# A change to a kernel

A Trainium2 kernel in Tile. Each change is traced through the code before it is run; then its result is given, and at the end why.

## The inputs

From the reference program:

~~~python
kernel_name = 'mk_gnn_resnorm_d2_gnn_r8_6a76eb'
~~~

The reference program's inputs, by name, type and shape:

~~~text
x: float32 [6250, 128]
src: int32 [100000]
dst: int32 [100000]
edge_attr_64: float32 [100000, 64]
L0_gnn_W_edge: float32 [64, 128]
L0_gnn_W_ne: float32 [256, 128]
L0_gnn_b_ne: float32 [128]
L0_gnn_W_self: float32 [128, 128]
L0_gnn_b_self: float32 [128]
L1_gnn_w_l: float32 [128, 128]
L1_gnn_b_l: float32 [128]
L1_gnn_w_r: float32 [128, 128]
L1_gnn_b_r: float32 [128]
L1_gnn_att: float32 [4, 32]
L1_gnn_bias: float32 [128]
L1_gnn_ln_w: float32 [128]
L1_gnn_ln_b: float32 [128]
~~~

## The kernel

This version passes the check below. Parts that the changes do not touch are left out, as marked.

~~~python
import itertools
from contextlib import ExitStack
import concourse.bass as bass
import concourse.tile as tile
from concourse import mybir
from concourse.masks import make_identity
from concourse._compat import with_exitstack
F32 = mybir.dt.float32
F32R = mybir.dt.float32r
I32 = mybir.dt.int32
AF = mybir.ActivationFunctionType
OP = mybir.AluOpType
AX = mybir.AxisListType
SP = mybir.EngineType.SP
P = 128
N = 6250
E = 100000
D = 128
DE = 64
H, C = 4, 32
SLOPE = 0.2
EPS = 1e-5
NB = -(-N // P)
NP = NB * P
TAIL = N - (NB - 1) * P
BG = 7
NG = NB // BG
G = 4
CH = 16
T = 784
NR = NP + P
HW = C + 1
BIG = 1e30
W = 96
GN = T // G
S = G * P
LAG = 2
def least(g):
    return N * (max(g - LAG, 0) / GN) ** 2
# ... lines 40 to 48 stand in the diff
TR = 112
LAST = E - (P - 1) * T
K0 = G
K1 = 3 * G
RA, RB = 2, 4
W0 = D + 1
# ... lines 55 to 58 left out
def gnn_resnorm(
    ctx: ExitStack,
    tc: tile.TileContext,
    x, src, dst, ea, w_edge, w_ne, b_ne, w_self, b_self,
    w_l, b_l, w_r, b_r, att, bias, ln_w, ln_b, out,
):
    nc = tc.nc
    PSUM = bass.MemoryType.PSUM
    const = ctx.enter_context(tc.tile_pool(name="const", bufs=1))
    dram = ctx.enter_context(tc.tile_pool(name="dram", bufs=1, space=bass.MemoryType.DRAM))
    xw_t = dram.tile([NP, D], F32, name="xw_t")
# ... lines 70 to 162 stand in the diff
        return t.unsqueeze(2).to_broadcast([t.shape[0], t.shape[1], n])
    def moments(pool, y):
        n = y.shape[1]
        st = pool.tile([P, n, nc.vector.BN_STATS_DIM], F32, name=f"ln_st{n}")
        mv = pool.tile([P, n, nc.vector.BN_AGGR_DIM], F32, name=f"ln_mv{n}")
        for b in range(n):
# ... lines 169 to 171 left out
        nc.vector.tensor_scalar(rs, mv[:, :, 1], EPS, None, op0=OP.add)
        nc.scalar.activation(rs, rs, AF.Sqrt)
        return mv, rs
    def normed(pool, y, z, mv, rs, act=False):
        n = y.shape[1]
        nc.vector.reciprocal(rs, rs)
        if act:
            nm = pool.tile([P, n], F32, name=f"ln_nm{n}")
            nc.vector.scalar_tensor_tensor(nm, mv[:, :, 0], -1.0, rs, op0=OP.mult, op1=OP.mult)
            for b in range(n):
                nc.scalar.activation(z[:, b, :], y[:, b, :], AF.Identity, bias=nm[:, b:b + 1], scale=rs[:, b:b + 1])
            return
# ... lines 184 to 205 stand in the diff
            b0 = g * BG
            if g < NG - 1:
                nc.sync.dma_start(xb, x[b0 * P:(b0 + BG) * P, :].rearrange("(b p) d -> p b d", p=P))
            else:
                nc.vector.memset(xb[:, BG - 1, :], 0.0)
# ... lines 211 to 220 stand in the diff
                nc.tensor.transpose(p[:, 2 * D:3 * D], XB[g][:, i, :], ident)
                xT = turned[b] = pool.tile([P, D], F32, name="nT", bufs=4)
                nc.scalar.copy(xT, p[:, 2 * D:3 * D])
            if b < lag:
                continue
            b -= lag
            g, i = divmod(b, BG)
            if i == 0:
                xw[g] = pool.tile([P, BG, D], F32, name="xw", bufs=2)
            p = banks.pop(b)
            nc.tensor.matmul(p[:, 0:2 * D], turned.pop(b), w_xs, start=True, stop=True)
            nc.vector.tensor_add(xw[g][:, i, :], p[:, 0:D], b_xs[:, 0:D])
            nc.vector.tensor_add(x1[:, b, :], p[:, D:2 * D], b_xs[:, D:])
            if i == BG - 1:
                b0 = g * BG
                nc.vector.tensor_add(x1[:, b0:b0 + BG, :], x1[:, b0:b0 + BG, :], XB.pop(g))
                nc.sync.dma_start(blocks(xw_t, 0, D, g), xw.pop(g))
                if g + 3 < NG:
                    load(g + 3)
    def first_output(pool, b0, s):
        n = s.shape[1]
# ... lines 242 to 246 left out
        nc.vector.tensor_tensor(y, s[:, :, 0:D], spread(rc, D), op=OP.mult)
        nc.vector.tensor_add(y, y, x1[:, bs, :])
        return y, *moments(pool, y)
    def turn(b, bank):
        nc.tensor.transpose(bank[:, 2 * D:3 * D], x1[:, b, :], ident)
    def times_lr(pool, bank):
        xT = pool.tile([P, D], F32, name="xT")
        nc.scalar.copy(xT, bank[:, 2 * D:3 * D])
        nc.tensor.matmul(bank[:, 0:2 * D], xT, w_lr, start=True, stop=True)
    def second_input(pool, banks, b0, r):
        n = r.shape[1]
        bs = slice(b0, b0 + n)
        for b in range(n):
            nc.vector.tensor_add(xl[:, b0 + b, :], banks[b][:, 0:D], b_lr[:, 0:D])
            nc.vector.tensor_add(r[:, b, 0:D], banks[b][:, D:2 * D], b_lr[:, D:])
        y = pool.tile([P, n, D], F32, name=f"y{n}")
        nc.vector.tensor_add(y, xl[:, bs, :], r[:, :, 0:D])
        nc.vector.scalar_tensor_tensor(y, y, SLOPE, y, op0=OP.mult, op1=OP.max)
        nc.vector.tensor_tensor(y, y, over(att_b, n), op=OP.mult)
        nc.vector.tensor_reduce(lself[:, bs, :], y.rearrange("p b (h c) -> p b h c", h=H), AX.X, OP.add)
    def ready(pool, b0, n, lnw_r=lnw_b):
        bs = slice(b0, b0 + n)
        st = pool.tile([P, n, nc.vector.BN_STATS_DIM], F32, name=f"rd_st{n}")
        for b in range(n):
            nc.vector.bn_stats(st[:, b, :], xl[:, b0 + b, :])
            nc.vector.bn_aggr(stat[:, b0 + b, :], st[:, b, :])
        nc.vector.tensor_tensor(xl[:, bs, :], xl[:, bs, :], over(lnw_r, n), op=OP.mult)
    def gather(to, table, index, t):
# ... lines 275 to 280 stand in the diff
            keep = ctx.enter_context(tc.tile_pool(name="near", bufs=1))
# ... lines 282 to 330 stand in the diff
            with tc.tile_pool(name="e0", bufs=3) as pool, tc.tile_pool(name="e0p", bufs=2, space=PSUM) as ps, \
                    tc.tile_pool(name="e0q", bufs=1, space=PSUM) as ps1, tc.manual_schedule():
                msgs = []
                for i in range(3):
                    m = pool.tile([P, G, 2, W0], F32R, name=f"msg{i}", bufs=1)
                    nc.vector.memset(m[:, :, 0, D:].bitcast(F32), 1.0)
# ... lines 337 to 343 stand in the diff
                    full = min(t0 + CH, E // P)
                    if full < t0 + CH:
                        nc.vector.memset(f[:, full - t0:, :], 0.0)
                    nc.sync.dma_start(f[:, 0:full - t0, :],
# ... lines 348 to 359 stand in the diff
                        nc.tensor.transpose(pt[:, g % 2, i, :], EF[c][:, o + 2 * i:o + 2 * i + 2, :], ident)
                def copy_edges(g):
                    FT[g] = pool.tile([P, G // 2, P], F32, name="fT")
                    nc.scalar.copy(FT[g], pt[:, g % 2])
                def turn_sources(g):
                    PX[g] = ps.tile([P, G, D], F32, name="ph", bufs=3)
                    for j in range(G):
                        nc.tensor.transpose(PX[g][:, j, :], XG[g][:, j, :], ident)
                def copy_sources(g):
                    XS[g] = pool.tile([P, G, D], F32, name="xs", bufs=2)
                    nc.scalar.copy(XS[g], PX.pop(g))
                def project(g):
                    ph = PH[g] = ps.tile([P, G, D], F32, name="ph", bufs=3)
                    fT = FT.pop(g)
                    for i in range(G // 2):
                        nc.tensor.matmul(ph[:, 2 * i:2 * i + 2, :], fT[:, i, :], wc, start=i == 0 or g >= RAW,
                                         stop=g >= RAW, skip_group_check=g < RAW)
                    if g < RAW:
                        xs = XS.pop(g)
                        for j in range(G):
                            nc.tensor.matmul(ph[:, j, :], xs[:, j, :], w_xs[:, 0:D], start=False, stop=j == G - 1,
                                             skip_group_check=True)
                def add_sources(g):
                    nc.vector.tensor_add(PH[g], PH[g], over(b_xs[:, 0:D], G) if g < RAW else XG[g])
                    XG.pop(g)
                def upper(g):
                    nc.scalar.activation(msgs[g % 3][:, :, 0, 0:D], PH[g], AF.Relu)
                def lower(g):
                    msg = msgs[g % 3]
                    nc.vector.scalar_tensor_tensor(msg[:, :, 1, 0:D], PH.pop(g), 0.0,
                                                   msg[:, :, 0, 0:D].bitcast(F32), op0=OP.max, op1=OP.subtract)
                def sum_up(g):
                    pa = PA[g] = ps.tile([W, 2, W0], F32, name="pa")
# ... lines 393 to 398 left out
                def window(g):
                    WIN[g] = pool.tile([W, W0], F32, name="win", bufs=4)
# ... lines 401 to 404 left out
                def rows_of(t, b0, n):
                    return t[b0 * P:(b0 + n) * P, :].rearrange("(b p) d -> p b d", p=P)
                SUMS, ROWS, NORM, BANK = {}, {}, {}, {}
                def f_load(b0, n):
                    SUMS[b0] = pool.tile([P, n, W0], F32, name=f"s{n}")
                    nc.sync.dma_start(SUMS[b0], rows_of(sum_t, b0, n))
                def f_mean(b0, n):
                    NORM[b0] = first_output(pool, b0, SUMS.pop(b0))
                def f_norm(b0, n):
                    y, mv, rs = NORM.pop(b0)
                    normed(pool, y, x1[:, b0:b0 + n, :], mv, rs)
                def f_turn(b0, n):
                    BANK[b0] = [ps1.tile([P, 3 * D], F32, name="pw") if n == 1 else
                                ps.tile([P, G * D], F32, name="ph", bufs=3) for _ in range(n)]
                    for i, p in enumerate(BANK[b0]):
# ... lines 420 to 426 left out
                def f_store(b0, n):
                    nc.sync.dma_start(rows_of(xl_t, b0, n), xl[:, b0:b0 + n, :])
                    nc.sync.dma_start(rows_of(xr_t, b0, n), ROWS.pop(b0))
                BEFORE = 4
                last = sum(c == GN - 1 for c in FINAL)
                steps = {}
                for b in range(NB - last):
                    for i, f in ((1, f_load), (3, f_mean), (4, f_norm), (5, f_turn), (6, f_times), (7, f_rows),
                                 (8, f_store)):
                        steps.setdefault(FINAL[b] + BEFORE + i, []).append((f, b, 1))
                for i, f in enumerate((f_load, f_mean, f_norm, f_turn, f_times, f_rows, f_store)):
                    steps.setdefault(GN + BEFORE + (0 if i == 0 else 7 + i), []).append((f, NB - last, last))
                PEs, DVEs, SPs = (f_turn, f_times), (f_mean, f_norm, f_rows), (f_load, f_store)
                def block_steps(s, kinds):
# ... lines 441 to 452 stand in the diff
                    def group(i):
                        return s - i if 0 <= s - i < GN else None
                    def do(f, i):
                        if group(i) is not None:
# ... lines 457 to 464 stand in the diff
                    do(project, 0)
                    do(turn_edges, -2)
                    if group(-1) is not None and s + 1 < RAW:
                        turn_sources(s + 1)
                    do(add_sources, 1)
                    do(upper, 1)
                    if group(2) is not None:
                        OH[s - 2] = onehot(pool, s - 2, F32R)
# ... lines 473 to 479 left out
            with tc.tile_pool(name="e1", bufs=3) as pool, tc.tile_pool(name="e1m", bufs=2) as mp, \
                    tc.tile_pool(name="e1c", bufs=1) as cp, \
                    tc.tile_pool(name="e1p", bufs=2, space=PSUM) as ps, \
                    tc.tile_pool(name="e1q", bufs=1, space=PSUM) as ps1, tc.manual_schedule():
                att_c = cp.tile([P, 1], F32, name="att_c")
                nc.sync.dma_start(att_c, att.rearrange("h (c o) -> (h c) o", o=1))
                attw = {}
                for mg in sorted(set(MACROS)):
                    attw[mg] = cp.tile([P, (H + 1) * mg], F32, name=f"attw{mg}")
                    nc.vector.memset(attw[mg], 0.0)
# ... lines 490 to 502 stand in the diff
                    DS[g] = pool.tile([W, S], F32, name="ds", bufs=9)
                    nc.sync.dma_start(DS[g], bass.AP(tensor=dpad.tensor, offset=dpad.offset + 1 + g * S,
                                                     ap=[[0, W], [1, S]]))
                def onehot_t(g):
                    nc.scalar.activation(DS[g], DS[g], AF.Abs, bias=nb[0:W, g:g + 1])
                    nc.scalar.activation(DS[g], DS[g], AF.Relu, bias=ones[0:W, 0:1], scale=-1.0)
                def both(g):
                    pz = PZ[g] = ps.tile([P, S], F32, name="pz")
                    for j in range(G):
                        nc.tensor.matmul(pz[:, j * P:(j + 1) * P], XG[g][:, j, :], ident, is_transpose=True,
                                         start=j == 0, stop=False, skip_group_check=True)
                    nc.tensor.matmul(pz, XR.pop(g), DS.pop(g), start=False, stop=True, skip_group_check=True)
                def copy_both(g):
                    Z[g] = pool.tile([P, S], F32, name="z")
                    nc.scalar.copy(Z[g], PZ[g])
                def leaky(g):
                    nc.vector.scalar_tensor_tensor(Z[g], Z[g], SLOPE, PZ.pop(g), op0=OP.mult, op1=OP.max)
# ... lines 520 to 527 left out
                def logits(g):
                    m = of[g]
                    i = g - m.g0
                    if i == 0:
                        m.plg = ps.tile([m.R, S], F32, name="plg")
                    nc.tensor.matmul(m.plg, attw[m.mg][:, m.mg - i:m.mg - i + m.R], Z.pop(g), start=i == 0,
# ... lines 534 to 560 left out
                    m.pe = ps1.tile([P, S], F32, name="pw")
# ... lines 562 to 580 left out
                    m.pv = ps1.tile([P, S], F32, name="pw")
# ... lines 582 to 597 left out
                def by_edge(m, i, t):
                    m.pw = ps1.tile([P, S], F32, name="pw")
# ... lines 600 to 622 left out
                def values_w(u):
                    m = of[u]
                    V[u] = pool.tile([P, G, H, HV], F32, name="v")
# ... lines 626 to 631 left out
                def sums(u):
                    m = of[u]
                    a, v = OH.pop(u), V.pop(u)
                    pa = PA[u] = ps.tile([W, H * HV], F32, name="pa")
# ... lines 636 to 644 left out
                def keep_sums(u):
                    WIN[u] = pool.tile([W, H * HV], F32, name="win", bufs=4)
# ... lines 647 to 649 left out
                def out_load(b0, n):
                    OUTS[b0] = pool.tile([P, n, H, HV], F32, name=f"s{n}")
# ... lines 652 to 683 left out
                def planned(s, only=None, but=()):
                    for f, of_what in at.get(s, ()):
                        if f not in but and (only is None or f in only):
# ... lines 687 to 689 left out
                for k, m in enumerate(MS):
                    begin.append(max(m.g0 + m.mg + 2, begin[k - 1] + 6 if k else 0))
                    plan(max(m.g0 + 1, begin[k - 2] + 7 if k > 1 else 0), m_load, m)
                    for i, f in enumerate(M_STEPS):
                        plan(begin[k] + i, f, m)
                    for u in range(m.g0, m.g0 + m.mg):
                        s = max(begin[k] + len(M_STEPS) + 1, when.get(u - 1, 0))
                        while busy.get(s, 0) >= (1 if s < GN - 30 else 2):
# ... lines 698 to 700 left out
                        assert s - 1 - (u - AHEAD) < BUFS
                due = {}
                for u in range(GN):
                    due.setdefault(when[u], []).append(u)
                stop = max(when.values())
                for b in range(NB - last):
                    s = when[FINAL[b]] + 1
                    for i, f in ((1, out_load), (4, out_weights), (5, output)):
                        plan(s + i, f, b, 1)
                    stop = max(stop, s + 5)
                stop += 1
                for i, f in enumerate((out_load, out_weights, output)):
                    plan(when[GN - 1] + 1 if i == 0 else stop, f, NB - last, last)
                early = 7
# ... lines 715 to 726 stand in the diff
                    if s + early < GN:
                        load_rows(s + early)
                    if 0 <= s - 1 < GN:
                        copy_both(s - 1)
                    if s < GN:
                        both(s)
                    if 0 <= s - 1 < GN:
                        leaky(s - 1)
                    if 0 <= s - 2 < GN:
                        logits(s - 2)
                    if s + 1 < GN:
                        onehot_t(s + 1)
                    for u in due.get(s, ()):
                        sums(u)
                        keep_sums(u)
                    for u in due.get(s + 1, ()):
                        values_w(u)
                        values(u)
# ... lines 745 to 752 stand in the diff
            earlier = keep.tile([P, P], F32, name="earlier")
            nc.gpsimd.affine_select(out=earlier, in_=ones, pattern=[[-1, P]], compare_op=OP.is_gt, fill=0.0,
                                    base=0, channel_multiplier=1)
            spare = keep.tile([P, 1], F32, name="spare")
            nc.gpsimd.iota(spare, pattern=[[0, 1]], base=NP, channel_multiplier=1,
                           allow_small_or_imprecise_dtypes=True)
            def edges_of(name, ap, fill):
                t = keep.tile([P, T], I32, name=name)
                nc.vector.memset(t, fill)
                for p0, p1 in ((0, 112), (112, P - 1)):
                    nc.sync.dma_start(t[p0:p1], ap[p0 * T:p1 * T].rearrange("(p t) -> p t", t=T))
                nc.sync.dma_start(t[P - 1:P, 0:LAST], ap[(P - 1) * T:E].rearrange("(p t) -> p t", p=1))
                return t
            src_i = edges_of("src_j", src, 0)
            dst_i = edges_of("dst_j", dst, N)
            dst_f = keep.tile([P, T], F32, name="dst_f")
            nc.vector.tensor_copy(dst_f, dst_i)
            dst_s = keep.tile([P, T], F32, name="dst_s")
            nc.vector.tensor_scalar(dst_s, dst_f, spare, None, op0=OP.subtract)
            put_i = keep.tile([P, T], I32, name="put_i")
            with tc.tile_pool(name="z0", bufs=1) as pool:
                zero = pool.tile([P, NR // P * W0], F32, name="zero")
                nc.gpsimd.memset(zero, 0.0)
                for t in sum_t:
                    nc.scalar.dma_start(t.rearrange("(p r) d -> p (r d)", p=P), zero)
            def same(ps, pool, g):
                pd = ps.tile([P, G, P], F32, name="pd", bufs=2)
                for j in range(G):
                    t = g * G + j
                    nc.tensor.transpose(pd[:, j, :], dst_f[:, t:t + 1].to_broadcast([P, P]), ident)
                eq = pool.tile([P, G, P], F32, name="eq")
                nc.vector.tensor_tensor(eq, pd, spread(dst_f[:, g * G:(g + 1) * G], P), op=OP.is_equal)
                return eq
            with tc.tile_pool(name="f0", bufs=3) as pool, tc.tile_pool(name="f0p", bufs=2, space=PSUM) as ps:
# ... lines 787 to 791 left out
                EF, XG = {}, {}
# ... lines 793 to 800 left out
                def gather0(g):
                    XG[g] = pool.tile([P, G, D], F32, name="xg", bufs=4)
                    for j in range(G):
                        gather(XG[g][:, j, :], xw_t, src_i, g * G + j)
                assert LAST % CH == 0 and CH % G == 0 and T % CH == 0
                ahead = 2
# ... lines 807 to 810 left out
                for g in range(T // G):
# ... lines 812 to 825 left out
                    pt = ps.tile([P, G // 2, P], F32, name="pt")
# ... lines 827 to 830 left out
                    ph = ps.tile([P, G, D], F32, name="ph")
                    for a in range(G // 2):
                        nc.tensor.matmul(ph[:, 2 * a:2 * a + 2, :], fT[:, a, :], wc, start=True, stop=True)
                    xg = XG.pop(g)
# ... lines 835 to 837 left out
                    rows = pool.tile([P, G, W0], F32, name="rows")
                    for a in range(G // 2):
                        pa = ps.tile([P, 2, W0], F32, name="pa")
# ... lines 841 to 850 left out
            with tc.tile_pool(name="m1", bufs=2) as pool, tc.tile_pool(name="m1p", bufs=2, space=PSUM) as ps:
# ... lines 852 to 864 left out
                        banks.append(ps.tile([P, 3 * D], F32, name="pw", bufs=BG))
# ... lines 866 to 872 left out
            with tc.tile_pool(name="f1", bufs=3) as pool, tc.tile_pool(name="f1s", bufs=2) as pool2, \
                    tc.tile_pool(name="f1p", bufs=1, space=PSUM) as ps:
                XG, RG = {}, {}
                def gather_xl(g):
                    XG[g] = pool.tile([P, G, D], F32, name="xg", bufs=RB)
# ... lines 878 to 887 left out
                for g in range(T // G):
                    if g + RA < T // G:
                        gather_xl(g + RA)
                    xg, r = XG.pop(g), RG.pop(g)
# ... lines 892 to 901 left out
                    for j in range(G):
                        pb = ps.tile([P, H, P], F32, name="pb", bufs=4)
                        for h in range(H):
                            nc.tensor.transpose(pb[:, h, :], lg[:, j, h:h + 1].to_broadcast([P, P]), ident)
                        ml = pool2.tile([P, H, P], F32, name="ml")
                        nc.vector.tensor_tensor(ml, pb, over(pen[:, j, :], H), op=OP.add)
                        nc.vector.tensor_reduce(mx[:, j, :], ml, AX.X, OP.max)
# ... lines 909 to 915 left out
                    nc.vector.tensor_tensor(v[:, :, :, 1:], xg.rearrange("p g (h c) -> p g h c", h=H),
                                            w[:, :, 0, :].unsqueeze(3).to_broadcast([P, G, H, C]), op=OP.mult)
                    nc.scalar.copy(r[:, :, WX:WM], mx)
                    rh = r[:, :, WM:].rearrange("p g (h c) -> p g h c", h=H)
                    nc.vector.tensor_tensor(rh, rh, w[:, :, 1, :].unsqueeze(3).to_broadcast([P, G, H, HW]),
                                            op=OP.mult)
                    for a in range(G // 2):
                        pa = ps.tile([P, 2, H * HW], F32, name="pa", bufs=2)
                        for b in range(2):
                            j = 2 * a + b
                            nc.tensor.matmul(pa[:, b, :], eq[:, j, :], v[:, j].rearrange("p h c -> p (h c)"),
                                             start=True, stop=True)
                        rr = r[:, 2 * a:2 * a + 2, WM:]
                        nc.vector.tensor_add(rr, pa, rr)
                    for j in range(G):
                        t = g * G + j
                        nc.gpsimd.indirect_dma_start(
                            out=run_t[t % K1][:, :],
                            out_offset=bass.IndirectOffsetOnAxis(ap=put_i[:, t:t + 1], axis=0),
# ... lines 935 to 941 stand in the diff
                    for k in range(K1):
                        (nc.sync, nc.scalar)[k % 2].dma_start(s[:, k], blocks(run_t[k], WX, W1, g))
                    m = pool.tile([P, BG, H], F32, name="m")
                    nc.vector.tensor_tensor(m, lself[:, bs, :], s[:, 0, :, 0:H], op=OP.max)
                    for k in range(1, K1):
                        nc.vector.tensor_tensor(m, m, s[:, k, :, 0:H], op=OP.max)
# ... lines 948 to 950 left out
                    nc.vector.tensor_sub(f[:, K1], lself[:, bs, :], m)
# ... lines 952 to 954 left out
                    nc.vector.tensor_tensor(a[:, :, :, 1:], xl[:, bs, :].rearrange("p b (h c) -> p b h c", h=H),
                                            f[:, K1].unsqueeze(3).to_broadcast([P, BG, H, C]), op=OP.mult)
                    for k in range(K1):
                        sk = s[:, k, :, H:].rearrange("p b (h c) -> p b h c", h=H)
                        nc.vector.tensor_tensor(sk, sk, f[:, k].unsqueeze(3).to_broadcast([P, BG, H, HW]), op=OP.mult)
# ... lines 960 to 962 left out
                    nc.vector.tensor_tensor(xl[:, bs, :].rearrange("p b (h c) -> p b h c", h=H), a[:, :, :, 1:],
                                            rc.unsqueeze(3).to_broadcast([P, BG, H, C]), op=OP.mult)
                    ready(pool, g * BG, BG)
    n_bad = nc.values_load(flag[0:1, 0:1], min_val=0, max_val=2 * E)
# ... lines 967 to 970 left out
    with tc.tile_pool(name="n2", bufs=3) as pool, tc.tile_pool(name="n2p", bufs=1, space=PSUM) as ps:
        nc.vector.tensor_scalar(stat[:, NB - 1, :], stat[:, NB - 1, :], valid, None, op0=OP.mult)
        def total(one):
            p = ps.tile([P, 1], F32, name="tot")
# ... lines 975 to 978 left out
        one = pool.tile([P, 1], F32, name="one")
# ... lines 980 to 995 left out
        nc.vector.scalar_tensor_tensor(wn, lnw_b, mi, lnb_b, op0=OP.mult, op1=OP.add)
# ... lines 997 to 1025 left out
    for i, (shape, dtype) in enumerate(_OUTS):
# ... lines 1027 to 1033 left out
~~~

## The check

Each version is built for the chip and then run in the instruction-level simulator with its race detector on. The run must end, and the outputs must be finite and agree with the reference within bounds. A version can fail by a data race, a semaphore race, a deadlock, NaN or inf, wrong values, a read of memory that it has not written, or a refusal by the build. The simulator fills memory that was never written with NaN and refuses most reads of bytes that still belong to an earlier tile. Tile gives a tile its slot at its first write; tiles of one tag take their slots in the order in which the code first writes them, while other ready work may be reordered; a deadlock over slots is found when the kernel is built.

## Change 1, to the kernel above

~~~diff
--- before.py
+++ after.py
@@ -40,9 +40,10 @@
 FINAL = [next((c for c in range(GN - 1) if least(c + 1) - 1 >= (b + 1) * P), GN - 1) for b in range(NB)]
 TV = -(-E // P)
 NOWHERE = 1e6
-RAW = 11
+RAW = 12
 MACROS = (12,) * 15 + (9, 7)
-AHEAD, BUFS = 4, 30
+AHEAD = 4
+BUFS = 30
 MG = max(MACROS)
 HV = C + 2
 CR, CC = 125, 800
@@ -70,93 +71,28 @@
     xl_t = dram.tile([NP, D], F32, name="xl_t")
     def blocks(t, c0, c1, g):
         return t[g * BG * P:(g + 1) * BG * P, c0:c1].rearrange("(b p) d -> p b d", p=P)
-    ident = const.tile([P, P], F32, name="ident")
-    make_identity(nc, ident)
-    ones = const.tile([P, P], F32, name="ones")
-    nc.vector.memset(ones, 1.0)
-    valid = const.tile([P, 1], F32, name="valid")
-    nc.gpsimd.affine_select(out=valid, in_=ones[:, 0:1], pattern=[[0, 1]], compare_op=OP.is_gt, fill=0.0,
-                            base=TAIL, channel_multiplier=-1)
-    def row(ap, n):
-        t = const.tile([P, n], F32, name=f"row_{ap.tensor.name}")
-        nc.sync.dma_start(t, bass.AP(tensor=ap.tensor, offset=ap.offset, ap=[[0, P], [1, n]]))
-        return t
-    wc = const.tile([P, 2 * D], F32, name="wc")
-    w_xs = const.tile([P, 2 * D], F32, name="w_xs")
-    b_xs = const.tile([P, 2 * D], F32, name="b_xs")
-    w_lr = const.tile([P, 2 * D], F32, name="w_lr")
-    b_lr = const.tile([P, 2 * D], F32, name="b_lr")
-    flag = const.tile([1, 1], I32, name="flag")
-    fst = const.tile([1, GN], I32, name="fst")
-    fst_f = const.tile([1, GN], F32, name="fst_f")
+    const_t = {}
+    def keep(name, *shape, dtype=F32):
+        const_t[name] = const.tile(list(shape), dtype, name=name)
+        return const_t[name]
+    ident, ones, valid = keep("ident", P, P), keep("ones", P, P), keep("valid", P, 1)
+    wc, w_xs, b_xs = keep("wc", P, 2 * D), keep("w_xs", P, 2 * D), keep("b_xs", P, 2 * D)
+    w_lr, b_lr = keep("w_lr", P, 2 * D), keep("b_lr", P, 2 * D)
+    att_b, bias_b, lnw_b, lnb_b = (keep(f"row_{n}", P, D) for n in ("att", "bias", "ln_w", "ln_b"))
+    flag = keep("flag", 1, 1, dtype=I32)
+    fst = keep("fst", 1, GN, dtype=I32)
+    fst_f = keep("fst_f", 1, GN)
     dpad = dram.tile([1, E + 2 * S], F32, name="dpad")
-    src_i = const.tile([P, T], I32, name="src_i")
-    def tile_rows(pool, ap, pad):
-        rows = pool.tile([TR, T // TR, P], I32, name="rows")
-        nc.vector.memset(rows[:, T // TR - 1, :], pad)
-        full = E // P
-        o = T - TR
-        nc.sync.dma_start(rows[:, 0:T // TR - 1, :], ap[0:o * P].rearrange("(c r p) -> r c p", r=TR, p=P))
-        nc.sync.dma_start(rows[0:full - o, T // TR - 1, :], ap[o * P:full * P].rearrange("(r p) -> r p", p=P))
-        nc.sync.dma_start(rows[full - o:full - o + 1, T // TR - 1, 0:E - full * P],
-                          ap[full * P:E].rearrange("(r p) -> r p", r=1))
-        rf = pool.tile([TR, T // TR, P], F32, name="rf")
-        for c in range(T // TR):
-            nc.vector.tensor_copy(rf[:, c, :], rows[:, c, :])
-        return rf
-    with tc.tile_pool(name="chk", bufs=1) as pool, tc.tile_pool(name="chkp", bufs=1, space=PSUM) as ps:
-        d = pool.tile([CR, CC + 1], I32, name="d")
-        nc.vector.memset(d[:, CC:], 2 * N)
-        nc.sync.dma_start(d[0:CR - 1], bass.AP(tensor=dst.tensor, offset=dst.offset, ap=[[CC, CR - 1], [1, CC + 1]]))
-        nc.sync.dma_start(d[CR - 1:CR, 0:CC], dst[E - CC:E].rearrange("(p t) -> p t", p=1))
-        sf = tile_rows(pool, src, 0)
-        for c in range(T // TR):
-            pt = ps.tile([P, TR], F32, name="pt", bufs=2)
-            nc.tensor.transpose(pt, sf[:, c, :], ident[0:TR, 0:TR])
-            nc.vector.tensor_copy(src_i[:, c * TR:(c + 1) * TR], pt)
-        nc.scalar.dma_start(fst, bass.AP(tensor=dst.tensor, offset=dst.offset, ap=[[S, 1], [S, GN], [1, 1]]))
-        nc.vector.memset(fst[:, 0:1], 0)
-        df = pool.tile([CR, CC], F32, name="df")
-        nc.vector.tensor_copy(df, d[:, 0:CC])
-        nc.sync.dma_start(dpad[0:1, 1:1 + E].rearrange("o (p t) -> (o p) t", p=CR), df)
-        fill = pool.tile([1, 2 * S], F32, name="fill")
-        nc.vector.memset(fill, NOWHERE)
-        nc.sync.dma_start(dpad[0:1, 0:1], fill[:, 0:1])
-        nc.sync.dma_start(dpad[0:1, 1 + E:], fill[:, 1:])
-        bad = pool.tile([CR, CC], F32, name="bad")
-        nc.vector.tensor_tensor(bad, d[:, 0:CC], d[:, 1:], op=OP.is_gt)
-        nbad = pool.tile([CR, 1], F32, name="nbad")
-        nc.vector.tensor_reduce(nbad, bad, AX.X, OP.add)
-        tot = ps.tile([1, 1], F32, name="tot")
-        nc.tensor.matmul(tot, ones[0:CR, 0:1], nbad, start=True, stop=True)
-        nc.vector.tensor_copy(fst_f, fst)
-        span = pool.tile([1, 2, GN], F32, name="span")
-        nc.vector.memset(span[:, 0, GN - 1:], float(N))
-        nc.vector.tensor_copy(span[:, 0, 0:GN - 1], fst_f[:, 1:])
-        nc.vector.tensor_sub(span[:, 0, :], span[:, 0, :], fst_f)
-        nc.vector.tensor_scalar(span[:, 0, :], span[:, 0, :], float(W), None, op0=OP.is_ge)
-        lim = pool.tile([1, GN], F32, name="lim")
-        nc.gpsimd.iota(lim, pattern=[[1, GN]], base=-LAG, channel_multiplier=0, allow_small_or_imprecise_dtypes=True)
-        nc.vector.tensor_scalar(lim, lim, 0.0, N ** 0.5 / GN, op0=OP.max, op1=OP.mult)
-        nc.vector.tensor_tensor(lim, lim, lim, op=OP.mult)
-        nc.vector.tensor_scalar(lim, lim, 0.5, None, op0=OP.subtract)
-        nc.vector.tensor_tensor(span[:, 1, :], fst_f, lim, op=OP.is_lt)
-        nspan = pool.tile([1, 1], F32, name="nspan")
-        nc.vector.tensor_reduce(nspan, span, AX.XY, OP.add)
-        nc.vector.tensor_tensor(flag, tot, nspan, op=OP.add)
-    nc.sync.dma_start(w_xs[:, 0:D], w_ne[0:D, :])
-    nc.sync.dma_start(w_xs[:, D:], w_self)
-    nc.scalar.dma_start(w_lr[:, 0:D], w_l)
-    nc.scalar.dma_start(w_lr[:, D:], w_r)
-    for t, k, v in ((b_xs, 0, b_ne), (b_xs, 1, b_self), (b_lr, 0, b_l), (b_lr, 1, b_r)):
-        nc.scalar.dma_start(t[:, k * D:(k + 1) * D], bass.AP(tensor=v.tensor, offset=v.offset, ap=[[0, P], [1, D]]))
-    att_b, bias_b, lnw_b, lnb_b = (row(v, D) for v in (att, bias, ln_w, ln_b))
-    nc.vector.tensor_add(b_lr[:, 0:D], b_lr[:, 0:D], bias_b)
-    nc.vector.tensor_sub(b_lr[:, D:], b_lr[:, D:], bias_b)
-    lself = const.tile([P, NB, H], F32, name="lself")
-    x1 = const.tile([P, NB, D], F32, name="x1")
-    xl = const.tile([P, NB, D], F32, name="xl")
-    stat = const.tile([P, NB, nc.vector.BN_AGGR_DIM], F32, name="stat")
+    src_i = keep("src_i", P, T, dtype=I32)
+    dl = keep("dl", P, T)
+    nb = keep("nb", P, GN)
+    sel = keep("sel", P, GN)
+    iota_w, iota_p = keep("iota_w", P, W), keep("iota_p", P, 1)
+    lself = keep("lself", P, NB, H)
+    x1 = keep("x1", P, NB, D)
+    xl = keep("xl", P, NB, D)
+    stat = keep("stat", P, NB, nc.vector.BN_AGGR_DIM)
+    ring = keep("ring", P, BUFS, G, D)
     def over(t, n):
         return t.unsqueeze(1).to_broadcast([t.shape[0], n, t.shape[1]])
     def spread(t, n):
@@ -184,22 +120,7 @@
         for b in range(n):
             nc.vector.tensor_scalar(z[:, b, :], y[:, b, :], mv[:, b, 0:1], rs[:, b:b + 1],
                                     op0=OP.subtract, op1=OP.mult)
-    with tc.tile_pool(name="we", bufs=1) as pool, tc.tile_pool(name="wep", bufs=1, space=PSUM) as ps:
-        we2 = pool.tile([P, D], F32, name="we2")
-        wn2 = pool.tile([P, D], F32, name="wn2")
-        nc.sync.dma_start(we2[0:DE], w_edge)
-        nc.sync.dma_start(we2[DE:], w_edge)
-        nc.sync.dma_start(wn2, w_ne[D:, :])
-        pt = ps.tile([P, D], F32, name="pt")
-        nc.tensor.transpose(pt, we2, ident)
-        weT = pool.tile([P, D], F32, name="weT")
-        nc.vector.tensor_copy(weT, pt)
-        pw = ps.tile([P, D], F32, name="pw")
-        nc.tensor.matmul(pw, weT, wn2, start=True, stop=True)
-        nc.vector.memset(wc, 0.0)
-        nc.vector.tensor_copy(wc[0:DE, 0:D], pw[0:DE])
-        nc.vector.tensor_copy(wc[DE:, D:], pw[DE:])
-    def first_nodes(pool, bank, lag=1):
+    def first_nodes(pool, bank, lag):
         XB = {}
         def load(g):
             xb = XB[g] = pool.tile([P, BG, D], F32, name="xb", bufs=3)
@@ -211,10 +132,14 @@
                 nc.sync.dma_start(xb[:, 0:BG - 1, :],
                                   x[b0 * P:(NB - 1) * P, :].rearrange("(b p) d -> p b d", p=P))
                 nc.sync.dma_start(xb[0:TAIL, BG - 1, :], x[(NB - 1) * P:, :])
-        for g in range(3):
-            load(g)
+        load(0)
+        yield
+        load(1)
+        yield
+        load(2)
         banks, turned, xw = {}, {}, {}
         for b in range(NB + lag):
+            yield
             if b < NB:
                 g, i = divmod(b, BG)
                 p = banks[b] = bank()
@@ -275,6 +200,153 @@
         nc.gpsimd.indirect_dma_start(
             out=to, out_offset=None, in_=table[0:min(table.shape[0], NP), :],
             in_offset=bass.IndirectOffsetOnAxis(ap=index[:, t:t + 1], axis=0))
+    def tiles_of(g):
+        return range(g * G, min((g + 1) * G, TV))
+    XG = {}
+    slots = itertools.cycle(range(BUFS))
+    def gather_group(g, table):
+        XG[g] = ring[:, next(slots)]
+        if len(tiles_of(g)) < G:
+            nc.vector.memset(XG[g], 0.0)
+        for t in tiles_of(g):
+            gather(XG[g][:, t - g * G, :], table, src_i, t)
+    with tc.tile_pool(name="p0", bufs=1) as pool, tc.tile_pool(name="p0p", bufs=1, space=PSUM) as ps, \
+            tc.manual_schedule():
+        LR = T // TR - 1
+        FULL = E // P
+        def rows_of(name, ap, pad):
+            rows = pool.tile([TR, LR + 1, P], I32, name=name)
+            nc.vector.memset(rows[:, LR, :], pad)
+            o = LR * TR
+            nc.sync.dma_start(rows[:, 0:LR, :], ap[0:o * P].rearrange("(c r p) -> r c p", r=TR, p=P))
+            nc.sync.dma_start(rows[0:FULL - o, LR, :], ap[o * P:FULL * P].rearrange("(r p) -> r p", p=P))
+            return rows
+        def spare_row(rows, ap):
+            r = FULL - LR * TR
+            nc.sync.dma_start(rows[r:r + 1, LR, 0:E - FULL * P], ap[FULL * P:E].rearrange("(r p) -> r p", r=1))
+        def turned(rows, name):
+            rf = pool.tile([TR, LR + 1, P], F32, name=name)
+            for c in range(LR + 1):
+                nc.vector.tensor_copy(rf[:, c, :], rows[:, c, :])
+                pt = ps.tile([P, TR], F32, name="pt", bufs=2)
+                nc.tensor.transpose(pt, rf[:, c, :], ident[0:TR, 0:TR])
+                yield c, pt
+        def on_each(t, ap):
+            nc.sync.dma_start(t, bass.AP(tensor=ap.tensor, offset=ap.offset, ap=[[0, P], [1, D]]))
+        nodes = first_nodes(pool, lambda: ps.tile([P, 4 * D], F32, name="bank", bufs=4), 2)
+        make_identity(nc, ident)
+        s_rows = rows_of("s_rows", src, 0)
+        nc.scalar.dma_start(fst, bass.AP(tensor=dst.tensor, offset=dst.offset, ap=[[S, 1], [S, GN], [1, 1]]))
+        nc.scalar.dma_start(w_xs[:, 0:D], w_ne[0:D, :])
+        nc.scalar.dma_start(w_xs[:, D:], w_self)
+        next(nodes)
+        d = pool.tile([CR, CC + 1], I32, name="d")
+        nc.vector.memset(d[:, CC:], 2 * N)
+        nc.sync.dma_start(d[0:CR - 1], bass.AP(tensor=dst.tensor, offset=dst.offset, ap=[[CC, CR - 1], [1, CC + 1]]))
+        nc.vector.memset(ones, 1.0)
+        nc.gpsimd.affine_select(out=valid, in_=ones[:, 0:1], pattern=[[0, 1]], compare_op=OP.is_gt, fill=0.0,
+                                base=TAIL, channel_multiplier=-1)
+        lim = pool.tile([1, GN], F32, name="lim")
+        for t, step, base, p in ((lim, GN, -LAG, 0), (iota_w, W, 0, 0), (iota_p, 1, 0, 1)):
+            nc.gpsimd.iota(t, pattern=[[1, step]], base=base, channel_multiplier=p, allow_small_or_imprecise_dtypes=True)
+        spare_row(s_rows, src)
+        for k, v in enumerate((b_ne, b_self)):
+            on_each(b_xs[:, k * D:(k + 1) * D], v)
+        nc.sync.dma_start(d[CR - 1:CR, 0:CC], dst[E - CC:E].rearrange("(p t) -> p t", p=1))
+        next(nodes)
+        we2 = pool.tile([P, D], F32, name="we2")
+        wn2 = pool.tile([P, D], F32, name="wn2")
+        nc.sync.dma_start(we2[0:DE], w_edge)
+        nc.sync.dma_start(we2[DE:], w_edge)
+        nc.sync.dma_start(wn2, w_ne[D:, :])
+        next(nodes)
+        d_rows = rows_of("d_rows", dst, int(NOWHERE))
+        spare_row(d_rows, dst)
+        nc.sync.dma_start(w_lr[:, 0:D], w_l)
+        nc.sync.dma_start(w_lr[:, D:], w_r)
+        for t, v in ((b_lr[:, 0:D], b_l), (b_lr[:, D:], b_r), (att_b, att), (bias_b, bias), (lnw_b, ln_w), (lnb_b, ln_b)):
+            on_each(t, v)
+        def sources():
+            before = None
+            for c, pt in itertools.chain(turned(s_rows, "s_f"), ((None, None),)):
+                if before is not None:
+                    nc.vector.tensor_copy(src_i[:, before[0] * TR:(before[0] + 1) * TR], before[1])
+                    if before[0] == 0:
+                        for g in range(RAW):
+                            gather_group(g, x)
+                before = c, pt
+        def w_product():
+            pt = ps.tile([P, TR + D], F32, name="one")
+            nc.tensor.transpose(pt[:, 0:D], we2, ident)
+            weT = pool.tile([P, D], F32, name="weT")
+            nc.vector.tensor_copy(weT, pt[:, 0:D])
+            pw = ps.tile([P, TR + D], F32, name="one")
+            nc.tensor.matmul(pw[:, 0:D], weT, wn2, start=True, stop=True)
+            nc.vector.memset(wc, 0.0)
+            nc.vector.tensor_copy(wc[0:DE, 0:D], pw[0:DE, 0:D])
+            nc.vector.tensor_copy(wc[DE:, D:], pw[DE:, 0:D])
+        nbad = pool.tile([CR, 1], F32, name="nbad")
+        def unsorted_pairs():
+            df = pool.tile([CR, CC], F32, name="df")
+            nc.vector.tensor_copy(df, d[:, 0:CC])
+            nc.sync.dma_start(dpad[0:1, 1:1 + E].rearrange("o (p t) -> (o p) t", p=CR), df)
+            fill = pool.tile([1, 2 * S], F32, name="fill")
+            nc.vector.memset(fill, NOWHERE)
+            nc.sync.dma_start(dpad[0:1, 0:1], fill[:, 0:1])
+            nc.sync.dma_start(dpad[0:1, 1 + E:], fill[:, 1:])
+            bad = pool.tile([CR, CC], F32, name="bad")
+            nc.vector.tensor_tensor(bad, d[:, 0:CC], d[:, 1:], op=OP.is_gt)
+            nc.vector.tensor_reduce(nbad, bad, AX.X, OP.add)
+        def bad_windows():
+            tot = ps.tile([P, TR + D], F32, name="one")
+            nc.tensor.matmul(tot[0:1, 0:1], ones[0:CR, 0:1], nbad, start=True, stop=True)
+            nc.vector.memset(fst[:, 0:1], 0)
+            nc.vector.tensor_copy(fst_f, fst)
+            span = pool.tile([1, 2, GN], F32, name="span")
+            nc.vector.memset(span[:, 0, GN - 1:], float(N))
+            nc.vector.tensor_copy(span[:, 0, 0:GN - 1], fst_f[:, 1:])
+            nc.vector.tensor_sub(span[:, 0, :], span[:, 0, :], fst_f)
+            nc.vector.tensor_scalar(span[:, 0, :], span[:, 0, :], float(W), None, op0=OP.is_ge)
+            nc.vector.tensor_scalar(lim, lim, 0.0, N ** 0.5 / GN, op0=OP.max, op1=OP.mult)
+            nc.vector.tensor_tensor(lim, lim, lim, op=OP.mult)
+            nc.vector.tensor_scalar(lim, lim, 0.5, None, op0=OP.subtract)
+            nc.vector.tensor_tensor(span[:, 1, :], fst_f, lim, op=OP.is_lt)
+            nspan = pool.tile([1, 1], F32, name="nspan")
+            nc.vector.tensor_reduce(nspan, span, AX.XY, OP.add)
+            nc.vector.tensor_tensor(flag, tot[0:1, 0:1], nspan, op=OP.add)
+        def destinations():
+            pb = ps.tile([P, TR + D], F32, name="one")
+            nc.tensor.matmul(pb[:, 0:GN], ones[0:1, :], fst_f, start=True, stop=True)
+            bb = pool.tile([P, GN], F32, name="bb")
+            nc.vector.tensor_copy(bb, pb[:, 0:GN])
+            nc.vector.tensor_scalar(nb, bb, iota_p, -1.0, op0=OP.add, op1=OP.mult)
+            step = pool.tile([P, GN], F32, name="step")
+            nc.vector.memset(step, 0.0)
+            nc.vector.tensor_sub(step[:, 1:], bb[:, 1:], bb[:, 0:GN - 1])
+            nc.vector.tensor_scalar(sel, step, iota_p, None, op0=OP.is_equal)
+            for c, pt in turned(d_rows, "d_f"):
+                nc.vector.tensor_sub(dl[:, c * TR:(c + 1) * TR].rearrange("p (g k) -> p g k", k=G),
+                                     pt.rearrange("p (g k) -> p g k", k=G),
+                                     spread(bb[:, c * TR // G:(c + 1) * TR // G], G))
+                yield
+        def biases():
+            nc.vector.tensor_add(b_lr[:, 0:D], b_lr[:, 0:D], bias_b)
+            nc.vector.tensor_sub(b_lr[:, D:], b_lr[:, D:], bias_b)
+        sources()
+        rest = None
+        for b, _ in enumerate(nodes):
+            if b == 4:
+                unsorted_pairs()
+            elif b == 8:
+                bad_windows()
+            elif b == 12:
+                w_product()
+            elif b == 16:
+                rest = destinations()
+            elif b == 40:
+                biases()
+            if rest is not None:
+                next(rest, None)
     def near():
         ctx = ExitStack()
         with ctx:
@@ -282,49 +354,21 @@
             sum_t = dram.tile([NR, W0], F32, name="sum_t")
             xr_t = dram.tile([NR, D], F32, name="xr_t")
             out_t = dram.tile([NR, H * HV], F32, name="out_t")
-            dl = keep.tile([P, T], F32, name="dl")
-            nb = keep.tile([P, GN], F32, name="nb")
-            sel = keep.tile([P, GN], F32, name="sel")
-            iota_w = keep.tile([P, W], F32, name="iota_w")
-            iota_p = keep.tile([P, 1], F32, name="iota_p")
-            nc.gpsimd.iota(iota_w, pattern=[[1, W]], base=0, channel_multiplier=0,
-                           allow_small_or_imprecise_dtypes=True)
-            nc.gpsimd.iota(iota_p, pattern=[[0, 1]], base=0, channel_multiplier=1,
-                           allow_small_or_imprecise_dtypes=True)
             kps = ctx.enter_context(tc.tile_pool(name="nearp", bufs=1, space=PSUM))
             rows_q = kps.tile([P, W + D], F32, name="rows_q")
             iota_q, lnw_q = rows_q[:, 0:W], rows_q[:, W:]
             nc.vector.tensor_copy(iota_q, iota_w)
             nc.vector.tensor_copy(lnw_q, lnw_b)
-            with tc.tile_pool(name="ix", bufs=2) as pool, tc.tile_pool(name="ixp", bufs=2, space=PSUM) as ps:
-                zero = pool.tile([P, H * HV], F32, name="zero", bufs=1)
-                nc.gpsimd.memset(zero, 0.0)
-                for t, n in ((sum_t, W0), (out_t, H * HV)):
-                    nc.scalar.dma_start(t[NP - P:NP, :], zero[:, 0:n])
-                    nc.scalar.dma_start(t[NP:NR, :], zero[:, 0:n])
-                nc.scalar.dma_start(xr_t[NP:NR, :], zero[:, 0:D])
-                pb = ps.tile([P, GN], F32, name="pb", bufs=1)
-                nc.tensor.matmul(pb, ones[0:1, :], fst_f, start=True, stop=True)
-                bb = pool.tile([P, GN], F32, name="bb", bufs=1)
-                nc.vector.tensor_copy(bb, pb)
-                nc.vector.tensor_scalar(nb, bb, iota_p, -1.0, op0=OP.add, op1=OP.mult)
-                step = pool.tile([P, GN], F32, name="step", bufs=1)
-                nc.vector.memset(step, 0.0)
-                nc.vector.tensor_sub(step[:, 1:], bb[:, 1:], bb[:, 0:GN - 1])
-                nc.vector.tensor_scalar(sel, step, iota_p, None, op0=OP.is_equal)
-                df = tile_rows(pool, dst, int(NOWHERE))
-                for c in range(T // TR):
-                    pt = ps.tile([P, TR], F32, name="pt")
-                    nc.tensor.transpose(pt, df[:, c, :], ident[0:TR, 0:TR])
-                    nc.vector.tensor_sub(dl[:, c * TR:(c + 1) * TR].rearrange("p (g k) -> p g k", k=G),
-                                         pt.rearrange("p (g k) -> p g k", k=G),
-                                         spread(bb[:, c * TR // G:(c + 1) * TR // G], G))
+            zero = keep.tile([P, H * HV], F32, name="zero")
+            nc.vector.memset(zero, 0.0)
+            for t, n in ((sum_t, W0), (out_t, H * HV)):
+                nc.scalar.dma_start(t[NP - P:NP, :], zero[:, 0:n])
+                nc.scalar.dma_start(t[NP:NR, :], zero[:, 0:n])
+            nc.scalar.dma_start(xr_t[NP:NR, :], zero[:, 0:D])
             def onehot(pool, g, dtype):
                 a = pool.tile([P, G, W], dtype, name="a")
                 nc.vector.tensor_tensor(a, over(iota_q, G), spread(dl[:, g * G:(g + 1) * G], W), op=OP.is_equal)
                 return a
-            def tiles_of(g):
-                return range(g * G, min((g + 1) * G, TV))
             def first_row(g):
                 return nc.values_load(fst[0:1, g:g + 1], engines=(SP,), min_val=0, max_val=N - 1,
                                       skip_runtime_bounds_check_because="a destination, from 0 to N - 1")
@@ -337,7 +381,7 @@
                     nc.vector.memset(m[:, :, 1, D:].bitcast(F32), 0.0)
                     msgs.append(m)
                 pt = ps1.tile([P, 2, G // 2, P], F32, name="pt")
-                EF, XG, FT, PX, XS, PH, OH, PA, WIN = {}, {}, {}, {}, {}, {}, {}, {}, {}
+                EF, FT, PX, XS, PH, OH, PA, WIN = {}, {}, {}, {}, {}, {}, {}, {}
                 def load_edges(c):
                     f = EF[c] = pool.tile([P, CH, DE], F32, name="ef")
                     t0 = c * CH
@@ -348,12 +392,6 @@
                                       ea[t0 * P:full * P, :].rearrange("(t p) d -> p t d", p=P))
                     if full < t0 + CH:
                         nc.sync.dma_start(f[0:E - full * P, full - t0, :], ea[full * P:E, :])
-                def gather0(g):
-                    XG[g] = pool.tile([P, G, D], F32, name="xg", bufs=RAW + 5)
-                    if len(tiles_of(g)) < G:
-                        nc.vector.memset(XG[g], 0.0)
-                    for t in tiles_of(g):
-                        gather(XG[g][:, t - g * G, :], x if g < RAW else xw_t, src_i, t)
                 def turn_edges(g):
                     c, o = divmod(g * G, CH)
                     for i in range(G // 2):
@@ -441,12 +479,6 @@
                     for f, b, n in steps.get(s, ()):
                         if f in kinds:
                             f(b, n)
-                ahead = RAW
-                for g in range(ahead):
-                    gather0(g)
-                turns = itertools.cycle(("ph", "pa", "ph", "pa"))
-                first_nodes(pool, lambda: ps.tile([P, G * D], F32, name=(n := next(turns)), bufs=3 if n == "ph" else 2),
-                            lag=2)
                 for c in range(2):
                     load_edges(c)
                 for s in range(-2, max(steps) + 1):
@@ -457,8 +489,8 @@
                             f(group(i))
                     if group(0) is not None and s * G % CH == 0 and s * G // CH + 2 < T // CH:
                         load_edges(s * G // CH + 2)
-                    if 0 <= s and s + ahead < GN:
-                        gather0(s + ahead)
+                    if 0 <= s and s + RAW < GN:
+                        gather_group(s + RAW, xw_t)
                     do(copy_edges, -1)
                     if group(0) is not None and s < RAW:
                         copy_sources(s)
@@ -490,13 +522,7 @@
                     for h in range(H):
                         hs = slice(h * C, (h + 1) * C)
                         nc.vector.tensor_copy(attw[mg][hs, (h + 1) * mg:(h + 1) * mg + 1], att_c[hs])
-                XG, XR, DS, PZ, Z, OH, V, PA, WIN, OUTS = {}, {}, {}, {}, {}, {}, {}, {}, {}, {}
-                def gather1(g):
-                    XG[g] = pool.tile([P, G, D], F32, name="xg", bufs=BUFS)
-                    if len(tiles_of(g)) < G:
-                        nc.vector.memset(XG[g], 0.0)
-                    for t in tiles_of(g):
-                        gather(XG[g][:, t - g * G, :], xl_t, src_i, t)
+                XR, DS, PZ, Z, OH, V, PA, WIN, OUTS = {}, {}, {}, {}, {}, {}, {}, {}, {}
                 def load_rows(g):
                     XR[g] = pool.tile([W, D], F32, name="xr", bufs=9)
                     nc.sync.dma_start(XR[g], xr_t[bass.ds(first_row(g), W), :])
@@ -715,12 +741,12 @@
                 for g in range(early):
                     load_rows(g)
                 for g in range(AHEAD):
-                    gather1(g)
+                    gather_group(g, xl_t)
                 onehot_t(0)
                 FIRST = (m_load, out_load, m_logits)
                 for s in range(stop + 1):
                     if s + AHEAD < GN:
-                        gather1(s + AHEAD)
+                        gather_group(s + AHEAD, xl_t)
                     for u in due.get(s - 1, ()):
                         store_sums(u) if u in WIN else None
                     planned(s, only=FIRST)
@@ -745,8 +771,6 @@
                         OH[u] = onehot(pool, u, F32)
                     planned(s, but=FIRST)
     def far():
-        with tc.tile_pool(name="n0", bufs=1) as pool, tc.tile_pool(name="n0p", bufs=2, space=PSUM) as ps:
-            first_nodes(pool, lambda: ps.tile([P, G * D], F32, name="pw"))
         with tc.tile_pool(name="far", bufs=1) as keep:
             sum_t = [dram.tile([NR, W0], F32, name=f"sum_t{k}") for k in range(K0)]
             run_t = [dram.tile([NR, W1], F32, name=f"run_t{k}") for k in range(K1)]
@@ -935,7 +959,7 @@
                             in_=r[:, j, :], in_offset=None)
                     if g + RA < T // G:
                         gather_run(g + RA)
-            with tc.tile_pool(name="n2f", bufs=2) as pool:
+            with tc.tile_pool(name="n2f", bufs=1) as pool:
                 for g in range(NG):
                     bs = slice(g * BG, (g + 1) * BG)
                     s = pool.tile([P, K1, BG, W1 - WX], F32, name="s")
~~~

### Trace

1. The hunks in order.
 - Constants: RAW 11 to 12; AHEAD and BUFS on separate lines, values unchanged.
 - Head: const tiles made by a helper `keep`. `dl`, `nb`, `sel`, `iota_w`, `iota_p` and a `ring` [P, 30, 4, 128] join the const pool. The old set-up, `chk` pool and `row` go.
 - The `we` pool goes; `first_nodes` becomes a generator.
 - New `gather_group` over `ring`, and new pool `p0` with PSUM tags `pt` (2), `bank` (4), `one` (1), under manual schedule.
 - `near`: the `ix` pool goes, `zero` moves to `keep`, `gather0`/`gather1` become `gather_group`, and `first_nodes` leaves e0.
 - `far`: `n0` goes; `n2f` has bufs=1.

2. Names. `keep` is a function in the kernel body, but `near` assigns `keep = ctx.enter_context(...)` and `far` has `as keep`, so both are locals there. `XG` is assigned in `far`, hence local to it. `near` no longer assigns it, so its reads and `gather_group` share the outer dict. `rows_of` is redefined inside e0 for its own use. `ready(..., lnw_r=lnw_b)` evaluates its default after `lnw_b` is made. All names resolve.

3. PSUM in `p0`. `bank` [P, 512] F32 is 2048 B, one bank, times 4; `pt` takes two; `one` [P, 240] is 960 B, one. The sum is 7 of 8. `pb[:, 0:GN]` needs 196 of 240 columns. In e0 `ph` 3, `pa` 2, `pt` 1, `pw` 1 and `rows_q` 1 make 8, unchanged.

4. Generator by hand. The three `next(nodes)` calls issue load(0), load(1), load(2) and stop at the yield of b=0. In the enumerate loop each trip runs one body: index 0 runs b=0 and stops at the yield of b=1; index 49 runs b=49; the next call runs b=50 and ends. So indices 0 to 49 occur, and 4, 8, 12, 16 and 40 are all reached. `rest` is advanced from index 16: seven yields, used up by 22, a default covering later calls. All seven column blocks of `dl` are written.

5. Could manual order deadlock on slots? At b, `bank()` is taken while b-1 and b-2 still wait; the matmul for b-2 follows, so three of four are live. `nT` likewise has three of four. `xb`: `load(g + 3)` follows `XB.pop(g)`, three live. `one`: `tot` is last read by the `flag` add at 8; `pt` of `w_product` is read into `weT` before `pw` is written; `pw` is copied at 12, before `pb` at 16. `pt` in `sources`: transpose c is issued with c-1 unread and c-2 already copied, two slots. Each release is traced before the write that needs it.

6. First writers. `ident` is made before any transpose; `w_xs` and `b_xs` are loaded before the first trip's matmul; `nbad` is written at 4 and read at 8; `fst_f` is written at 8 and read at 16. `we2` and `wn2` are loaded before 12; `biases` at 40 follows the loads of `b_lr` and `bias_b`. `iota_p` comes from the three-way loop with channel_multiplier 1, width 1, the same values as the removed `[[0, 1]]` pattern.

7. Index tiles. LR = 784/112 - 1 = 6, FULL = 781, o = 672, so rows 0 to 108 of the last block are full, and row 109 gets 32 values over the memset pad; rows 110 and 111 stay pad. The memset precedes all these DMAs on the same bytes, and Tile tracks that. `turned(s_rows)` follows `spare_row(s_rows, src)`. The final `(None, None)` flushes c=6.

8. Early gathers. After c=0 is copied, `src_i` columns 0 to 111 hold data; 12 groups read columns 0 to 47 from `x`. e0 treats `g < RAW` as raw, and the gather at s=0 takes group 12 from `xw_t`. At s=183 it takes group 195, tiles 780 and 781 only, with a memset first. Count: 12 + 184 = 196 groups, none skipped. `xw_t` is fully stored by `p0` before, and those DRAM accesses go through Tile's tiles.

9. Does the ring overwrite rows still needed? In e0 about 12 ahead plus a few in flight stay below 30. In e1 group u is gathered at step u-4 and its slot next at step u+26 by u+30, at the head of that step. `values(u)` runs at when[u]-1, and `assert s - 1 - (u - AHEAD) < BUFS` gives when[u]-1 ≤ u+25. e1 starts at slot 196 mod 30 = 16, and the cycle stays consistent. Gathers and reads of a slot are ordered by Tile's access history, since `ring` is an ordinary tile. A release no longer guards the slot, but trace order keeps it right.

10. SBUF. Const in bytes: ring 61440, x1 and xl 50176, src_i and dl 6272, nb, sel, fst, fst_f 3136, five weight tiles 5120, rows 2048, ident and ones 1024, lself 784, stat and iota under 1000: about 131000. `p0` adds roughly 55 KB. e1 trades its 30-buffer tag for the ring. In `far`, five [P, 784] index tiles add 15680; `n2f` has `s` of 12·7·136·4 = 45696 plus `a` 3696 and small tiles, near 200 KB against about 208 KiB. Two buffers would not have fitted; one does, by roughly 14 KB. The f1 pool's tiles are partly left out, so its total cannot be formed.

11. `n2f` with bufs=1: the printed tags `s`, `m` are written once per trip and last read within it, so trips serialise. Lines 948-950, 952-954 and 960-962 are left out.

12. Legality. `make_identity`, `affine_select` and `iota` touch SBUF only. The `wc` copies read PSUM partitions DE upward on VectorE into the same partitions. `flag` takes one PSUM input, `tot[0:1, 0:1]`; the rule in the Trainium skill's PSUM page, at most one tensor input from PSUM for VectorE, holds. `zero` is now a VectorE memset and feeds the same scalar DMAs.

13. Weighing: no fault follows from the printed lines. The riskiest new access is the e1 gather into a ring slot whose rows a late `values` still reads; `assert s - 1 - (u - AHEAD) < BUFS` closes it. The residual risk is SBUF space in `far`. The forecast is a pass.

Verdict before the run: it passes the check (chance of passing: 80 in 100).

### Result

The version passed the check. It also gave the right result on a Trainium2 chip.

## Why change 1 passed

A near version deadlocked:

~~~text
DeadlockException: Deadlock detected!
Tile xg_10308 (needed by I-10311, InstDMACopy from kernel.py::200) is waiting for a slot of tag 'xg' (without tag= or offset=, a tile's tag is its name) of pool 'gathered' (bufs=30); all of that tag's slots are held by xg_10015, xg_10047, xg_10079, xg_10111, xg_10143, xg_10175, xg_10207, xg_10239, xg_10271, xg_156, xg_169, xg_182, xg_195, xg_208, xg_221, xg_234, xg_247, xg_260, xg_273, xg_286, xg_299, xg_9800, xg_9813, xg_9826, xg_9839, xg_9854, xg_9882, xg_9918, xg_9951, xg_9983.
[cut]
~~~

From that version to this one:

~~~diff
--- before.py
+++ after.py
@@ -93,5 +93,5 @@
     xl = keep("xl", P, NB, D)
     stat = keep("stat", P, NB, nc.vector.BN_AGGR_DIM)
-    gathered = ctx.enter_context(tc.tile_pool(name="gathered", bufs=BUFS))
+    ring = keep("ring", P, BUFS, G, D)
     def over(t, n):
         return t.unsqueeze(1).to_broadcast([t.shape[0], n, t.shape[1]])
@@ -204,6 +204,7 @@
         return range(g * G, min((g + 1) * G, TV))
     XG = {}
+    slots = itertools.cycle(range(BUFS))
     def gather_group(g, table):
-        XG[g] = gathered.tile([P, G, D], F32, name="xg")
+        XG[g] = ring[:, next(slots)]
         if len(tiles_of(g)) < G:
             nc.vector.memset(XG[g], 0.0)
~~~

The riskiest place is the lifetime of gathered rows. Twelve groups are gathered in `p0` and read later in `near`, where more groups follow. `ring = keep("ring", P, BUFS, G, D)` is one const tile, so `XG[g] = ring[:, next(slots)]` only takes a view and no group waits for a pool slot. Reuse is then ordered by Tile's tracking of accesses to one tile. In e1, group u's slot is refilled at step u+26, and `assert s - 1 - (u - AHEAD) < BUFS` keeps `values` at u+25 or earlier.

The near version used `gathered.tile([P, G, D], F32, name="xg")`. Its message lists 30 holders: 12 numbered `xg_156` to `xg_299`, likely the `RAW` groups from `p0`, and 18 numbered `xg_9800` to `xg_10271`, likely e1's groups 0 to 17. `xg_10308` would be the 31st, e1's group 18, gathered at s=14. By then `add_sources` has been issued for all of e0's groups, but `values` for none of e1's, so no slot was free.

The deciding rule, from the message: a new tile of a tag cannot start while all its slots are held. Why the 12 consumed `p0` tiles stayed held is likely that they are written outside a conditional around `near`, whose instructions are scheduled as one unit, and read inside it. That conditional stands in left-out lines.

The trace in hindsight. The forecast was right. Step 9 decided it: the slot arithmetic, the assert, and "A release no longer guards the slot".

Step 11 is false: "the printed tags `s`, `m` are written once per trip". Per trip `s` receives 12 DMAs and 12 in-place multiplies, and `m` 12 writes. Step 12 is false in a detail: only the second `wc` copy reads PSUM partitions DE upward; the first reads `pw[0:DE, 0:D]`.

Step 5 tested slot deadlock only inside `p0`; tiles held from `p0` into `near`, where the near version failed, were not examined. Step 10's space total for `far` and step 11 rested partly on left-out lines. The result settles that the build finds room and no deadlock, and that the run passed in the simulator and on a chip. Whether that run took the `far` branch is not shown.

To carry over. When a pool is hoisted so that tiles written in one section are read in a later one, count the tag's holders until the first extra tile, and check whether their releases can occur inside the later section. A single tile indexed as a ring needs no slot per group, but its reuse distance must then be proved, as the assert does here for e1.
